# A change to a kernel

A Trainium2 kernel in raw Bass. Each change is traced through the code before it is run; then its result is given, and at the end why.

## The inputs

From the reference program:

~~~python
kernel_name = 'mk_seq_postln_d1_jaxref_r8_310f0e'
~~~

The reference program's inputs, by name, type and shape:

~~~text
L0_attn_x: float32 [16, 512, 128]
L0_attn_Wq: float32 [128, 128]
L0_attn_Wk: float32 [128, 128]
L0_attn_Wv: float32 [128, 128]
L0_attn_Wo: float32 [128, 128]
L0_attn_G1: float32 [128, 8]
L0_attn_G2: float32 [8, 128]
L0_attn_gamma: float32 [128]
L0_attn_beta: float32 [128]
L0_attn_theta: float32 [16, 1, 8]
L0_ffn_router_w: float32 [8, 128]
L0_ffn_rg: float32 [8, 128, 512]
L0_ffn_ru: float32 [8, 128, 512]
L0_ffn_rd: float32 [8, 512, 128]
L0_ffn_sg: float32 [128, 1024]
L0_ffn_su: float32 [128, 1024]
L0_ffn_sd: float32 [1024, 128]
~~~

## The kernel

This version passes the check below. Parts that the changes do not touch are left out, as marked.

~~~python
import concourse.bass as bass
from concourse import mybir
from contextlib import ExitStack
f32 = mybir.dt.float32
f32r = mybir.dt.float32r
bf16 = mybir.dt.bfloat16
i32 = mybir.dt.int32
u32 = mybir.dt.uint32
ALU = mybir.AluOpType
ACT = mybir.ActivationFunctionType
AX = mybir.AxisListType
P = 128
D = 128
B, S = 16, 512
NC = S // P
T = 64
NS = S // T - 1
H, HD = 16, 8
E, FR, FS = 8, 512, 1024
CAP = int(1.25 * B * S / E)
SLOTS = E * CAP
RW = D + 3
NT = B * S
NOWHERE = 4.0 * NT
CT = CAP // P
LATE = 3
NB = 6
DIRECT = 10
# ... lines 29 to 36 left out
def build(nc, x, wqk, wvg, g1t, g2, wo, gamma, beta, theta, rwt, rg, ru, rd, sg, su, sd, out):
# ... lines 38 to 40 left out
    with ctx:
        def sb(name, shape, dt=f32):
            return ctx.enter_context(nc.sbuf_tensor(name, shape, dt))
        def sem(name):
            return ctx.enter_context(nc.semaphore(name))
        xg_d = nc.dram_tensor("dispatched_rows", [SLOTS, RW], f32, kind="Internal").ap()
# ... lines 47 to 49 left out
        ident = sb("ident", [P, P])
        causal = sb("causal", [P, T])
        before = sb("before", [P, P], bf16)
# ... lines 53 to 61 left out
        empty = sb("empty", [P, CT * RW])
# ... lines 63 to 65 left out
        COARSE, FINE = S // 32, 32
        PARTS = 2 * (COARSE + FINE)
# ... lines 68 to 77 left out
        xin = sb("xin", [P, 2, NC, D])
        xb = sb("xb", [P, 2, NC, D])
        xhi = xgT_hi[:, 1, 0:2 * S].rearrange("p (i n) -> p i n", i=2)
        xlo = xgT_lo[:, 1, 0:2 * S].rearrange("p (i n) -> p i n", i=2)
        sq = sb("sq", [P, 2, S])
        QT = sb("QT", [P, 2, 2, 2, 2 * P])
        KT = sb("KT", [P, 2, 2, S])
# ... lines 85 to 87 left out
        VP = sb("VP", [P, 2, NC, 512])
# ... lines 89 to 99 left out
        s1 = sb("s1", [P, NC, D])
        before_f, g1t_s, g2_s = wv[:, 0], s1[0:8, 0], s1[0:8, 1]
        x1 = sb("x1", [P, 2, NC, RW])
        x1T = sb("x1T", [P, S])
# ... lines 104 to 148 left out
        x1t = sb("x1t", [P, 2, NC, D])
# ... lines 150 to 157 left out
        EB2 = ctx.enter_context(nc.psum_tensor("energy_banks", [P, 2, 512], f32))
        EG2 = ctx.enter_context(nc.psum_tensor("energy_and_gate_banks", [P, 2, 512], f32))
        banks = [ctx.enter_context(nc.psum_tensor(f"bank{i}", [P, 512], f32)) for i in range(4)]
        PB, OB, SBK, GB, UB = banks[0:2], EG2[:, 0], banks[2], EG2[:, 1], banks[3]
# ... lines 162 to 165 left out
        pe_xT = sem("x_transposed")
        pe_qk = sem("qk_projected")
        pe_vg = sem("vg_projected")
# ... lines 169 to 173 left out
        pe_x1T = sem("x1_transposed")
# ... lines 175 to 179 left out
        a_x1h = sem("x1hi_ready"); v_x1l = sem("x1lo_ready"); a_sf = sem("shared_silu"); v_h = sem("shared_hidden"); v_xs = sem("shared_added")
        pe_pos = sem("positions")
        a_xhi = sem("xhi_ready"); a_silu = sem("silu_ready"); a_v = sem("v_ready"); a_th = sem("gate_ready")
        a_kt = sem("kt_ready"); a_out = sem("out_copied"); a_x1T = sem("x1T_ready"); a_tw = sem("route_tanh")
        v_xlo = sem("xlo_ready"); v_qk = sem("qk_turned"); v_mask = sem("energies_masked"); v_S = sem("state_masked")
        v_y = sem("gated"); v_bn = sem("stats"); v_ag = sem("moments"); v_ve = sem("variance_eps"); v_ln = sem("ln_steps")
        v_x1 = sem("x1_ready"); v_lg = sem("logits_copied"); v_rt = sem("route_steps"); v_M = sem("choices_ready")
        v_gap = sem("gap_ready"); v_slot = sem("slots_ready"); v_pos = sem("positions_read")
        v_e0 = sem("first_expert_noted"); v_tok = sem("tokens_noted")
# ... lines 189 to 195 stand in the diff
        e_w = sem("e_weights_split"); s_ld = sem("shared_loaded"); sd_ld = sem("shared_down_loaded_again"); s_w = sem("shared_split")
        e_ix = sem("e_goal_steps"); e_goal = sem("e_goals")
# ... lines 198 to 203 left out
        def need(eng, s, value):
            if value > 0:
                eng.wait_ge(s, value)
        def last(n):
            return min(n, B - 1)
# ... lines 209 to 213 left out
        def shared_turn(b):
            if 2 <= b < DIRECT + 2:
                return b - 2
            return None
        def spare_turn(b, k):
            return 2 * (b - DIRECT - 2) + k
        def loads_of_q(b):
            return P * b + P // 2 if b >= 0 else 0
        def q_by_head(eng, par, g2, h, loaded):
            rows = slice(16 * h, 16 * h + 16)
            eng.dma_start(QM[rows, g2, :, :, h % 2].rearrange("p t c n -> p (t c) n"),
                          QT[rows, par, g2].rearrange("p t (c n) -> p (t c) n", c=2)).then_inc(loaded, 16)
        products = KT[:, 0].rearrange("p i (a b) -> p i a b", b=FINE)
        coarse = [sines[:, i, 0:2 * COARSE].rearrange("p (t a) -> p t a", t=2).unsqueeze(3).broadcast_to([P, 2, COARSE, FINE])
                  for i in (0, 1)]
        fine = [sines[:, i, 2 * COARSE:PARTS].rearrange("p (t b) -> p t b", t=2).unsqueeze(2).broadcast_to([P, 2, COARSE, FINE])
# ... lines 230 to 239 left out
        def masks_before_spare(b, k):
            if b == DIRECT + 2:
                return 8 * b + (3, 5)[k]
# ... lines 243 to 248 stand in the diff
            return SBK[:, P:P + 8 * NC]
# ... lines 250 to 257 left out
        SPARE, RELOADED, AGAIN = DIRECT, DIRECT + 1, DIRECT + 2
# ... lines 259 to 269 left out
        def _(sp):
# ... lines 271 to 291 left out
            xg_r = xg_d.rearrange("(e p j) d -> e p j d", e=E, p=P)
            def step(b, par):
# ... lines 294 to 315 left out
                if within(b, -1, 14):
# ... lines 317 to 319 left out
                    for g2 in (0, 1):
                        need(sp, pe_E, 8 * b + 4 * g2 + 4)
                        for h in range(4 if b == -1 else 8):
                            q_by_head(sp, 1 - par, g2, h, g_qm[g2])
                if b == B:
                    sp.wait_ge(pe_av, 4 * B)
                    keep_sum(SPARE, DIRECT)
                    sp.dma_start(sd_s, sd.rearrange("(f p) d -> p f d", p=P)).then_inc(sd_ld, 16)
                    load_weights(0, 0)
                if b == B + 1:
                    keep_sum(RELOADED, DIRECT + 1)
                    sp.wait_ge(g_sc, P * (B + 1))
                    load_rows(0, 0)
                    sp.wait_ge(e_ldx, 16)
                    load_rows(1, 1)
                    keep_sum(AGAIN, B - 2)
# ... lines 336 to 376 left out
        def _(gp):
# ... lines 378 to 417 left out
            g.iota(x1[:, 1, :, D], [[1, NC]], base=-S, channel_multiplier=NC,
# ... lines 419 to 422 left out
            g.tensor_tensor(wqk_lo, sq[:, 0], wqk_hi.bitcast(f32), ALU.subtract).then_inc(v_wq, 1)
# ... lines 424 to 432 stand in the diff
            gp.wait_ge(v_qk, 2)
            for g2 in (0, 1):
                for h in range(4, 8):
                    q_by_head(gp, 0, g2, h, g_q0[g2])
            xg_r = xg_d.rearrange("(e p j) d -> e p (j d)", e=E, p=P)
            gp.wait_ge(ld_w, 4 * 16)
            def step(b, par):
                f = b + 1
                def first_rstd(n):
# ... lines 442 to 454 stand in the diff
                                             oob_is_err=False).then_inc(g_sc, 16)
                if b in (1, 2):
                    gp.wait_ge(c_pool, 23)
                    gp.wait_ge(g_qm[1], loads_of_q(b))
                    for e in (range(2) if b == 1 else range(2, E)):
                        gp.dma_start(xg_r[e], empty[:]).then_inc(g_sc, 16)
                if 3 <= b < DIRECT + 2:
                    need(gp, pe_av, 4 * b + 1)
                    dispatch(b - 1, (0,))
                    need(gp, pe_S, NS * b + 4)
                    dispatch(b - 1, (1, 2, 3))
                    first_rstd(b)
                    need(gp, pe_S, NS * b + 6)
                    dispatch(b - 1, (4, 5, 6, 7))
# ... lines 469 to 500 left out
                elif b == B - 1:
# ... lines 502 to 507 left out
                    need(gp, pe_S, NS * b + 4)
                    dispatch(b - 1, (4, 5))
                    first_rstd(b)
                    need(gp, pe_av, 4 * b + 2)
                    dispatch(b - 1, (6,))
                    need(gp, pe_S, NS * b + 6)
# ... lines 514 to 519 stand in the diff
                                    ALU.pow).then_inc(g_r2, 1)
                if within(b, -1, 14):
                    need(gp, ld_x, 16 * (f + 1))
                    need(gp, v_ln, 8 * (f - 1))
                    g.tensor_tensor(xb[:, 1 - par], xin[:, 1 - par], bet[:].unsqueeze(1).broadcast_to([P, NC, D]),
                                    ALU.add).then_inc(g_xb, 1)
                if b == 0:
                    gp.wait_ge(s_ld, 48)
                    for i in range(3):
                        hi, lo = (ws_hi[:, i], ws_lo[:, i]) if i < 2 else (flat(sd_hi), flat(sd_lo))
                        g.tensor_copy(hi, sraw[i]).then_inc(s_w, 1)
# ... lines 531 to 537 stand in the diff
            def split(k, kp):
                for i in (0, 1):
# ... lines 540 to 542 left out
                    g.tensor_tensor(we_lo[:, kp, i], wraw[:, kp, i], we_hi[:, kp, i].bitcast(f32),
                                    ALU.subtract).then_inc(e_w, 1)
# ... lines 545 to 547 left out
            def step(e, par):
# ... lines 549 to 552 left out
                for n, (t0, cnt) in enumerate(GROUPS):
                    need(gp, e_y, 3 * e + n + 1)
                    for t in range(t0, t0 + cnt):
                        g.indirect_dma_start(out=sum_d, out_offset=bass.IndirectOffsetOnAxis(ap=goal_i[:, par, t:t + 1], axis=0),
                                             in_=ye[:, par, t, :], in_offset=None, bounds_check=NT - 1,
                                             oob_is_err=False, compute_op=ALU.add).then_inc(e_sc[par], 16)
# ... lines 559 to 569 left out
        def _(act):
# ... lines 571 to 578 left out
            def silu(f, par, i):
                need(act, pe_qk, 4 * f + i + 1)
                need(act, v_qk, 4 * f + i - 1)
                if f == 0 and i == 0:
                    act.wait_ge(v_wq, 1)
                a.activation(sq[:, i % 2], PB[i % 2][:], ACT.Silu).then_inc(a_silu, 1)
# ... lines 585 to 606 left out
            def hidden_hi(b, f, q=None):
                q = shared_turn(b) if q is None else q
                if q is not None:
# ... lines 610 to 613 left out
                    a.activation(hs_hi[:, f], sf[:, n % SF], ACT.Copy).then_inc(a_hh, 1)
            def copy_down(q):
                need(act, pe_dn, q + 1)
                need(act, pe_dT, q)
                a.activation(down_T(q), UB[:], ACT.Copy).then_inc(a_dT, 1)
# ... lines 619 to 628 stand in the diff
                def rows_hi():
                    need(act, a_x1T, b - 1)
                    a.activation(xhi[:, 1], x1T[:], ACT.Copy).then_inc(a_x1h, 1)
                def keys_by_token():
                    for i in (0, 1):
                        need(act, pe_kt, 2 * f + i + 1)
                        need(act, pe_S, NS * (f - 1))
                        a.activation(Kt[:, fp, 2 * i:2 * i + 2], PB[i][:].rearrange("p (c n) -> p c n", c=2),
                                     ACT.Copy).then_inc(a_kt, 1)
                def opening():
                    input_hi()
                    clear(q_space[:, 0:16 * P], 16 * P).then_inc(z_qm, 1)
                    act.wait_ge(v_ang, 1)
                    a.activation(sines[:], sines[:], ACT.Sin).then_inc(c_sin, 1)
                    act.wait_ge(ld_g, 3 * 16)
                    act.wait_ge(c_g, 1)
# ... lines 645 to 660 stand in the diff
                    silu(f, fp, 0)
                    if b == 0:
                        silu(f, fp, 1)
# ... lines 664 to 669 left out
                    if b == 0:
                        act.wait_ge(c_pool, 23)
                        a.activation(before[:], before_f, ACT.Copy).then_inc(a_bf, 1)
# ... lines 673 to 760 left out
                def last_block():
                    s0, s1 = spare_turn(b, 0), spare_turn(b, 1)
# ... lines 763 to 782 left out
            def second_choice(b, par):
                need(act, v_gap, b - 1)
                a.activation(x1[:, par, :, D + 2], gapr[:], ACT.Tanh, scale=0.5).then_inc(a_tw, 1)
# ... lines 786 to 789 left out
            def spread_silu(r, f):
                n = 8 * r + f
                need(act, pe_gt, n + 1)
                need(act, v_h, n - 1)
                if r == RELOADED and f == 0:
                    need(act, v_hl, 8 * RELOADED)
                a.activation(sf[:, f % 2], (GB[:], EB2[:, 0])[f % 2], ACT.Silu).then_inc(a_sf, 1)
            copy_down(SPARE)
            copy_out(B - 1, 3, 1)
# ... lines 799 to 819 stand in the diff
                need(act, m_x1T, n)
                a.activation(x1T[:], PB[1][:], ACT.Copy).then_inc(m_a, 1)
                need(act, m_a, n)
                need(act, pe_up, 8 * r)
                a.activation(xhi[:, 1], x1T[:], ACT.Copy).then_inc(a_x1h, 1)
            def step(e, par):
                def split(k, kp, groups):
                    for i in groups:
# ... lines 828 to 831 left out
                        a.activation(xgT_hi[:, kp, P * t0:P * (t0 + n)], PB[(3 * kp + i) % 2][:, 0:P * n],
                                     ACT.Copy).then_inc(e_hi, 1)
# ... lines 834 to 884 left out
        def _(dve):
# ... lines 886 to 888 left out
            def link(ins):
                n_c[0] += 1
                ins.then_inc(c_dve, 1)
                dve.wait_ge(c_dve, n_c[0])
# ... lines 893 to 908 left out
            for k, part in enumerate(TWO_PI):
                link(v.scalar_tensor_tensor(sines[:], turns[:], -part, angles if k == 0 else sines[:], ALU.mult, ALU.add))
            link(v.scalar_tensor_tensor(sines[:], shift_by[:], 6.283185307179586, sines[:], ALU.mult, ALU.add))
            v.tensor_scalar(sines[:], sines[:], PI_IN, -PI_IN, ALU.min, ALU.max).then_inc(v_ang, 1)
            dve.wait_ge(a_xhi, 1)
# ... lines 914 to 921 stand in the diff
                need(dve, a_silu, 4 * f + i + 1)
                need(dve, pe_av, 4 * (f - 1))
                if i < 2:
                    need(dve, g_qm[1], loads_of_q(f - 2))
# ... lines 926 to 930 left out
                v.tensor_tensor(dst, activated, angles, ALU.mult).then_inc(v_qk, 1)
            def mask(b, par, c):
                if within(b, 0, B - 1):
                    need(dve, pe_av, 4 * b + c - 1)
                    for i in (0, 1):
                        need(dve, pe_E, 8 * b + 2 * c + i + 1)
                        v.tensor_tensor(EM[:, c % 2, i].rearrange("p (r h) n -> p r h n", r=2),
                                        (EG2, EB2)[i][:, :, 0:4 * T].rearrange("p r (h n) -> p r h n", h=4),
                                        causal[:].unsqueeze(1).unsqueeze(1).broadcast_to([P, 2, 4, T]), ALU.mult).then_inc(v_mask, 1)
            def mask_state(b, k):
                if within(b, 0, B - 1) and k < NS:
                    need(dve, pe_S, NS * b + k + 1)
                    need(dve, pe_av, 4 * (b - 1) + (k + 1) // 2 + 1)
                    v.tensor_tensor(SM[:, k], SBK[:, 0:128], headmask[:].rearrange("p t n -> p (t n)"),
                                    ALU.mult).then_inc(v_S, 1)
            def shared_add(q, rows, bank=UB):
                if q <= SPARE:
                    need(dve, pe_dT, q + 1)
                else:
                    need(dve, pe_dn, q + 1)
                need(dve, xs_free, q + 1)
                v.tensor_tensor(xs[:, q % 2], rows, bank[:].rearrange("p (c d) -> p c d", c=NC), ALU.add).then_inc(v_xs, 1)
            def shared_hidden(b, f, q=None):
                q = shared_turn(b) if q is None else q
                if q is not None:
                    n = 8 * q + f
                    need(dve, a_sf, n + 1)
                    need(dve, pe_up, n + 1)
                    v.tensor_tensor(sf[:, n % SF], sf[:, n % SF], UB[:], ALU.mult).then_inc(v_h, 1)
            def hidden_lo(b, f, q=None):
                q = shared_turn(b) if q is None else q
                if q is not None:
                    n = 8 * q + f
                    need(dve, a_hh, n + 1)
                    v.tensor_tensor(hs_lo[f], sf[:, n % SF], hs_hi[:, f].bitcast(f32), ALU.subtract).then_inc(v_hl, 1)
            def moments(src, dst, n, s_bn, s_ag):
# ... lines 967 to 970 left out
                    v.bn_aggr(dst[:, c], st[:, c]).then_inc(s_ag, 1)
                need(dve, s_ag, 4 * n + 4)
            def scale_x1(b, buf):
                need(dve, g_r2, b)
                need(dve, g_sc, P * (b - 1))
                need(dve, sp_x1b, rows_stored(b - 1))
                for c in range(NC):
                    v.tensor_scalar(x1[:, buf, c, 0:D], s1[:, c], mv2[:, c, 0:1], rr[:, buf, 0, c:c + 1],
                                    ALU.subtract, ALU.mult).then_inc(v_x1, 1)
                v.tensor_scalar(x1[:, buf, :, D], x1[:, buf, :, D], 2.0 * S, None, ALU.add).then_inc(v_tok, 1)
            def gate_norm(b):
                need(dve, pe_wo, b)
                need(dve, a_th, 2 * b)
                v.scalar_tensor_tensor(y2[:].rearrange("p c d -> p (c d)"), th[:, (b - 1) % 2], 1.0, PB[0][:], ALU.add,
                                       ALU.mult).then_inc(v_y, 1)
            def gate_moments(b):
                need(dve, v_y, b)
                moments(y2, mv, 2 * (b - 1), v_bn, v_ag)
                v.tensor_scalar(ve[:], mv[:, :, 1], 4 * EPS, None, ALU.add).then_inc(v_ve, 1)
            def centre(b):
                for c in range(NC):
                    v.scalar_tensor_tensor(wv[:, c], y2[:, c], mv[:, c, 0:1], gam[:], ALU.subtract,
                                           ALU.mult).then_inc(v_ln, 1)
            def add_input(b):
                need(dve, v_ln, 8 * (b - 1) + 4)
                need(dve, g_xb, b)
                need(dve, g_r1, b)
                for c in range(NC):
                    v.scalar_tensor_tensor(s1[:, c], wv[:, c], rs[:, c:c + 1], xb[:, (b - 1) % 2, c], ALU.mult,
                                           ALU.add).then_inc(v_ln, 1)
            def second_moments(b):
                need(dve, v_ln, 8 * b)
                moments(s1, mv2, 2 * (b - 1) + 1, v_bn, v_ag)
                v.tensor_scalar(vq[:, 0], mv2[:, :, 1], EPS, None, ALU.add).then_inc(v_M2, 1)
            def mean_square(b):
                need(dve, v_M2, 3 * (b - 1) + 1)
                v.reciprocal(vq[:, 1], vq[:, 0]).then_inc(v_M2, 1)
                need(dve, v_M2, 3 * (b - 1) + 2)
                v.tensor_tensor(vq[:, 1], vq[:, 1], mv2[:, :, 1], ALU.mult).then_inc(v_M2, 1)
                need(dve, v_M2, 3 * (b - 1) + 3)
                v.tensor_scalar(vq[:, 1], vq[:, 1], EPS_RMS, None, ALU.add).then_inc(v_ve, 1)
            def copy_logits(b):
                need(dve, pe_lg, b - 1)
                v.tensor_copy(lg[:].rearrange("p c e -> p (c e)"), PB[1][:, 0:8 * NC]).then_inc(v_lg, 1)
            def two_best(b):
                R = 9 * (b - 2)
                need(dve, v_lg, b - 1)
                for c in range(NC):
                    v.max(m8[:, c], lg[:, c]).then_inc(v_rt, 1)
                need(dve, v_rt, R + 4)
                for c in range(NC):
                    v.max_index(ix8[:, c], m8[:, c], lg[:, c]).then_inc(v_rt, 1)
            def choices(b, par):
                R = 9 * (b - 2)
                v.tensor_tensor(gap[:], m8[:, :, 0], m8[:, :, 1], ALU.subtract).then_inc(v_rt, 1)
                need(dve, v_rt, R + 9)
                v.tensor_tensor(gapr[:], gap[:], rr[:, par, 1], ALU.mult).then_inc(v_gap, 1)
                v.tensor_copy(ixf[:].rearrange("p k c -> p c k"), ix8[:, :, 0:2]).then_inc(v_M, 1)
                need(dve, v_M, 6 * (b - 2) + 1)
                v.tensor_tensor(oh[:], iota8[:], ixf[:].rearrange("p k c -> p (k c)").unsqueeze(2).broadcast_to([P, 2 * NC, 8]),
                                ALU.is_equal).then_inc(v_M, 1)
                need(dve, v_M, 6 * (b - 2) + 2)
                v.tensor_tensor(mb[:], oh[:, 0:NC], oh[:, NC:2 * NC], ALU.add).then_inc(v_M, 1)
            def read_positions(b):
                need(dve, pe_pos, b - 1)
                posb = position_bank(b).rearrange("p (c e) -> p c e", c=NC)
                v.tensor_scalar(over[:], posb, float(CAP), FAR, ALU.is_ge, ALU.mult).then_inc(v_P, 1)
                v.tensor_tensor(slotv[:], posb, eoff[:], ALU.add).then_inc(v_pos, 1)
            def slots(b, par):
# ... lines 1040 to 1045 left out
                v.tensor_copy(x1[:, par, :, D + 1], ixf[:, 0]).then_inc(v_e0, 1)
                for k in (0, 1):
                    v.tensor_tensor(pick[:, NC * k:NC * (k + 1)], oh[:, NC * k:NC * (k + 1)], slotv[:],
                                    ALU.mult).then_inc(v_M, 1)
# ... lines 1050 to 1052 left out
                v.tensor_scalar(slot[:, par], slotf[:], float(SLOTS), None, ALU.min).then_inc(v_slot, 1)
            def step(b, par):
# ... lines 1055 to 1079 stand in the diff
                    if back:
                        gate_norm(b)
                    mask_state(b, 2)
                    mask(b, par, 1)
                    mask_state(b, 3)
# ... lines 1085 to 1151 left out
                def with_spare_pairs():
                    s0, s1 = spare_turn(b, 0), spare_turn(b, 1)
                    mask_state(b, 0)
                    if b == DIRECT + 2:
# ... lines 1156 to 1176 left out
                        two_best(b)
                        mask(b, par, 2)
                        mask_state(b, 5)
                        turn(f, fp, 2)
                        turn(f, fp, 3)
# ... lines 1182 to 1196 stand in the diff
                        scale_x1(b - 1, par)
                        mask_state(b, 2)
                        shared_hidden(b, s0, SPARE)
                        turn(f, fp, 0)
                        mask(b, par, 1)
# ... lines 1202 to 1209 left out
                        mask(b, par, 2)
                        mask_state(b, 5)
                        centre(b)
                        add_input(b)
                        two_best(b)
# ... lines 1215 to 1229 stand in the diff
                    shared_hidden(b, s0, SPARE)
                    scale_x1(b - 1, par)
                    mask_state(b, 2)
                    gate_norm(b)
                    shared_hidden(b, s1, SPARE)
# ... lines 1235 to 1256 stand in the diff
                    first_blocks()
                elif b < DIRECT + 2:
# ... lines 1259 to 1264 left out
            def spread_hidden(r, f):
                n = 8 * r + f
                need(dve, a_sf, n + 1)
                need(dve, pe_up, n + 1)
                if f == 0:
                    need(dve, pe_dn, r)
                v.tensor_tensor(hs[:, f], sf[:, f % 2], (UB[:], EB2[:, 1])[f % 2], ALU.mult).then_inc(v_h, 1)
# ... lines 1272 to 1308 stand in the diff
                def goals(k, kp):
                    need(dve, e_ldx, 16 * (k + 1))
                    v.tensor_scalar(second[:], xg[:, kp, :, D + 1], expert[:, 0:1], 2.0, ALU.is_equal,
                                    ALU.mult).then_inc(e_ix, 1)
                    need(dve, e_ix, 4 * k + 1)
                    v.scalar_tensor_tensor(second[:], second[:], 1.0, xg[:, kp, :, D + 2], ALU.subtract,
                                           ALU.mult).then_inc(e_ix, 1)
                    v.tensor_scalar(expert[:], expert[:], 1.0, None, ALU.add).then_inc(e_ix, 1)
                    need(dve, e_ix, 4 * k + 3)
                    v.tensor_scalar(share[:, kp], second[:], 0.5, 0.5, ALU.mult, ALU.add).then_inc(e_ix, 1)
# ... lines 1319 to 1418 left out
        def _(pe):
# ... lines 1420 to 1425 left out
            def project(f, i):
                bank = i % 2
# ... lines 1428 to 1433 stand in the diff
                        pe.wait_ge(a_g, 1)
# ... lines 1435 to 1441 left out
                three(PB[bank][:], wqk_hi[:, cols], wqk_lo[:, cols], xhi[:, 0], xlo[:, 0]).then_inc(pe_qk, 1)
            def down_by_column(q, parts):
                for f in parts:
# ... lines 1445 to 1449 left out
                    ins = t.matmul(UB[:], sd_lo[:, f], hs_hi[:, f], start=False, stop=(f == 7))
                    if f == 7:
                        ins.then_inc(pe_dn, 1)
            def down_back(q, bank):
                need(pe, a_dT, q + 1)
                for c in range(NC):
                    ins = t.transpose(bank[:, P * c:P * (c + 1)], down_T(q)[:, P * c:P * (c + 1)], ident[:])
# ... lines 1457 to 1477 left out
            def step(b, par):
# ... lines 1479 to 1533 left out
                def shared_up(f, q=None):
# ... lines 1535 to 1542 left out
                    three(UB[:], ws_hi[:, 1, ff], ws_lo[:, 1, ff], xhi[:, 1], xlo[:, 1]).then_inc(pe_up, 1)
# ... lines 1544 to 1555 left out
                def energies_and_state(c):
# ... lines 1557 to 1567 stand in the diff
                    if f == 0:
                        pe.wait_ge(v_wvg, 1)
                    for c in (0, 1):
                        tok = slice(P * (2 * i + c), P * (2 * i + c + 1))
                        ins = three_r(PB[i][:, 256 * c:256 * c + 256], tok)
                    ins.then_inc(pe_vg, 1)
                def keys_turned():
                    need(pe, v_qk, 4 * f + 4)
                    for i in (0, 1):
                        need(pe, a_v, 4 * f + 2 * i + 2)
                        need(pe, a_th, 2 * f + i + 1)
                        for c in (0, 1):
                            for half in (0, 1):
                                ins = t.transpose(PB[i][:, 256 * c + P * half:256 * c + P * half + P],
                                                  KT[:, fp, half, P * (2 * i + c):P * (2 * i + c + 1)], ident[:])
                        ins.then_inc(pe_kt, 1)
                def opening():
                    input_turned()
                    pe.wait_ge(ld_g, 3 * 16)
                    t.matmul(PB[1][:, 0:D], g1t_s, g2_s, start=True, stop=True).then_inc(c_g, 1)
                    pe.wait_ge(a_wq, 1)
                    pe.wait_ge(v_wq, 1)
                    for i in range(4):
# ... lines 1591 to 1599 stand in the diff
                    if back:
# ... lines 1601 to 1707 left out
                def last_block():
                    s0, s1 = spare_turn(b, 0), spare_turn(b, 1)
# ... lines 1710 to 1716 left out
                    turn_x1(b, par)
# ... lines 1718 to 1720 left out
                    states_and_out(2)
# ... lines 1722 to 1732 stand in the diff
                    first_blocks()
# ... lines 1734 to 1739 left out
            def turn_x1(b, par):
                need(pe, v_x1, 4 * (b - 1))
                need(pe, a_kt, 2 * last(b) + 2)
                need(pe, v_lg, b - 2)
                if b == B:
                    need(pe, v_pos, b)
                for c in range(NC):
                    ins = t.transpose(PB[1][:, P * c:P * (c + 1)], x1[:, par, c, 0:D], ident[:])
                ins.then_inc(pe_x1T, 1)
            def project_out(b):
# ... lines 1750 to 1754 left out
                for c in range(NC):
                    ins = t.matmul(PB[0][:, P * c:P * (c + 1)], oT[:, (b - 1) % 2, P * c:P * (c + 1)], wo_s[:],
                                   start=True, stop=True)
                ins.then_inc(pe_wo, 1)
            def logits(b):
                need(pe, a_x1T, b - 1)
                need(pe, a_silu, 4 * last(b + 1) + 2)
                for c in range(NC):
                    ins = t.matmul(PB[1][:, 8 * c:8 * c + 8], x1T[:, P * c:P * (c + 1)], rwt_s[:], start=True, stop=True)
# ... lines 1764 to 1773 stand in the diff
                mf = mb[:].rearrange("p c e -> p (c e)")
                for k in (1, 2, 3):
                    t.matmul(o[:, 8 * k:8 * NC], ones[:], mf[:, 0:8 * (NC - k)], start=False, stop=False,
                             skip_group_check=True)
                t.matmul(o, before[:], mf, start=False, stop=True).then_inc(pe_pos, 1)
# ... lines 1779 to 1786 left out
            def spread_pair(r, f):
                n = 8 * r + f
                ff = slice(P * f, P * (f + 1))
                if f == 0:
                    need(pe, a_x1h, r + 1)
                    need(pe, v_x1l, r + 1)
                if r == RELOADED and f < 2:
                    (need(pe, a_sf, n), need(pe, v_mask, 8 * B))[f]
                need(pe, a_sf, n - 1)
                three((GB[:], EB2[:, 0])[f % 2], ws_hi[:, 0, ff], ws_lo[:, 0, ff], xhi[:, 1], xlo[:, 1]).then_inc(pe_gt, 1)
                need(pe, v_h, n - 1)
                if f == 0:
                    if r == RELOADED:
                        need(pe, a_dT, r)
                    else:
                        need(pe, v_xs, r)
                three((UB[:], EB2[:, 1])[f % 2], ws_hi[:, 1, ff], ws_lo[:, 1, ff], xhi[:, 1], xlo[:, 1]).then_inc(pe_up, 1)
            def spread_down(r, cs):
                need(pe, v_h, 8 * r + 7)
                need(pe, sd_ld, 16)
                for c in cs:
                    for f in range(8):
                        if c == 0 and f == 7:
                            need(pe, v_h, 8 * (r + 1))
                        ins = t.matmul(UB[:, P * c:P * (c + 1)], hs[:, f, P * c:P * (c + 1)], sd_s[:, f],
                                       start=(f == 0), stop=(f == 7))
                if NC - 1 in cs:
                    ins.then_inc(pe_dn, 1)
            def turn_again(k, rows):
                need(pe, a_x1h, RELOADED + k)
                need(pe, v_x1l, RELOADED + k)
                for c in range(NC):
                    ins = t.transpose(OB[:, P * c:P * (c + 1)], rows[:, c, 0:D], ident[:])
                ins.then_inc(pe_again, 1)
            attend(B - 1, 1, 3)
# ... lines 1822 to 1844 stand in the diff
                need(pe, m_x1[1 - n % 2], 16 * ((n + 1) // 2 + 1))
                for c in range(NC):
                    ins = t.transpose(PB[1][:, P * c:P * (c + 1)], x1t[:, 1 - n % 2, c], ident[:])
                ins.then_inc(m_x1T, 1)
            def step(e, par):
                def turn_rows(k, kp, groups):
                    need(pe, e_ldx, 16 * (k + 1))
                    for i in groups:
# ... lines 1853 to 1855 left out
                        for c in range(n):
                            ins = t.transpose(PB[bank][:, P * c:P * (c + 1)], xg[:, kp, t0 + c, 0:D], ident[:])
                        ins.then_inc(e_xT, 1)
# ... lines 1859 to 1872 left out
                def down(n):
# ... lines 1874 to 1876 left out
                    for c in range(GROUPS[n][1]):
                        for f in range(4):
                            ins = t.matmul((OB, SBK)[hp][:, P * c:P * (c + 1)], he[:, hp, f, P * c:P * (c + 1)],
# ... lines 1880 to 1949 left out
~~~

## The check

Each version is built for the chip and then run in the instruction-level simulator with its race detector on. The run must end, and the outputs must be finite and agree with the reference within bounds. A version can fail by a data race, a semaphore race, a deadlock, NaN or inf, wrong values, a read of memory that it has not written, or a refusal by the build. The simulator fills memory that was never written with NaN and refuses most reads of bytes that still belong to an earlier tile.

## Change 1, to the kernel above

~~~diff
--- before.py
+++ after.py
@@ -189,7 +189,7 @@
         v_M2 = sem("mean_square_steps"); v_P = sem("slot_steps")
         g_xb = sem("x_beta"); g_r1 = sem("rstd1"); g_r2 = sem("rstd2")
         g_sc = sem("rows_dispatched")
-        g_prod = sem("table_products"); g_q0 = (sem("first_q_by_head_first"), sem("first_q_by_head_second")); g_qm = (sem("q_by_head_first"), sem("q_by_head_second"))
+        g_q0 = (sem("first_q_by_head_first"), sem("first_q_by_head_second")); g_qm = (sem("q_by_head_first"), sem("q_by_head_second"))
         sp_x1 = sem("sums_stored"); xs_free = sem("sums_kept")
         e_ld = sem("expert_weights_loaded"); e_ldx = sem("expert_rows_loaded"); e_xT = sem("e_transposed"); e_gt = sem("e_gate"); e_gu = sem("e_up"); e_dn = sem("e_down")
         e_hi = sem("e_xhi"); e_lo = sem("e_xlo"); e_silu = sem("e_silu"); e_h = sem("e_hidden"); e_y = sem("e_copied")
@@ -243,6 +243,8 @@
             return 8 * b + ((-1, 1) if b == B - 1 else (-1, 5))[k]
         def no_ffn(b):
             return DIRECT + 2 <= b < B
+        def input_bank(n):
+            return (UB if n == 1 else PB[0])[:]
         def position_bank(b):
             if no_ffn(b):
                 return (UB[:] if b < B - 1 else PB[1])[:, 0:8 * NC]
@@ -424,9 +426,6 @@
             g.memset(empty[:], 0.0).then_inc(c_pool, 1)
             gp.wait_ge(c_pool, 22)
             g.memset(empty[:].rearrange("p (j w) -> p j w", w=RW)[:, :, D:D + 1], NOWHERE).then_inc(c_pool, 1)
-            gp.wait_ge(c_sin, 1)
-            for i in (0, 1):
-                g.tensor_tensor(products[:, i], coarse[1][:, i], fine[0][:, i], ALU.mult).then_inc(g_prod, 1)
             gp.wait_ge(a_wvg, 1)
             g.tensor_tensor(wvg_lo, wvg_s, wvg_hi.bitcast(f32), ALU.subtract).then_inc(v_wvg, 1)
             gp.wait_ge(z_qm, 1)
@@ -442,13 +441,13 @@
                     need(gp, v_ve, 2 * n - 1)
                     g.tensor_tensor(rs[:], ve[:], minus_half[:, 0:NC], ALU.pow).then_inc(g_r1, 1)
                 def dispatch(n, js):
-                    need(gp, g_sc, P * (n - 1))
+                    need(gp, g_sc, P)
                     need(gp, v_slot, n - 1)
                     need(gp, v_e0, n - 1)
                     need(gp, v_tok, n - 1)
                     need(gp, a_tw, n - 1)
                     for j in js:
-                        if n == B - 1 and j == 3:
+                        if n == B - 1 and j == 4:
                             first_rstd(B)
                         g.indirect_dma_start(out=xg_d, out_offset=bass.IndirectOffsetOnAxis(ap=slot[:, n % 2, j:j + 1], axis=0),
                                              in_=x1[:, n % 2, j % NC, :], in_offset=None, bounds_check=SLOTS - 1,
@@ -514,6 +513,8 @@
                     dispatch(b - 1, (7,))
                 elif b > 0 and b < 3:
                     first_rstd(b)
+                if b == B - 1:
+                    dispatch(b, (0,))
                 if within(b, 1, B):
                     need(gp, v_ve, 2 * b)
                     g.tensor_tensor(rr[:, 1 - par], vq[:], minus_half[:].rearrange("p (a c) -> p a c", a=2),
@@ -531,7 +532,7 @@
                         gp.wait_ge(s_w, 2 * i + 1)
                         g.tensor_tensor(lo, sraw[i], hi.bitcast(f32), ALU.subtract).then_inc(s_w, 1)
                 if b >= B - 1:
-                    dispatch(b, range(2 * NC))
+                    dispatch(b, range(b == B - 1, 2 * NC))
             stage1(gp, step, range(-1, B + 2))
             gp.wait_ge(pe_vg, 2 * B)
             gp.wait_ge(pe_dn, SPARE + 1)
@@ -619,10 +620,10 @@
             def step(b, par):
                 f, fp = b + 1, 1 - par
                 front, core = within(b, -1, 14), within(b, 0, B - 1)
-                def input_hi():
-                    need(act, pe_xT, f + 1)
-                    need(act, pe_vg, 2 * f)
-                    a.activation(xhi[:, 0], PB[0][:], ACT.Copy).then_inc(a_xhi, 1)
+                def input_hi(n=f):
+                    need(act, pe_xT, n + 1)
+                    need(act, pe_vg, 2 * n)
+                    a.activation(xhi[:, 0], input_bank(n), ACT.Copy).then_inc(a_xhi, 1)
                 def rows_turned():
                     need(act, pe_x1T, b - 1)
                     a.activation(x1T[:], PB[1][:], ACT.Copy).then_inc(a_x1T, 1)
@@ -645,16 +646,17 @@
                     a.activation(wvg_s[:, D:2 * D], PB[1][:, 0:D], ACT.Copy).then_inc(a_g, 1)
                     act.wait_ge(a_g, 1)
                     a.activation(wvg_hi, wvg_s, ACT.Copy).then_inc(a_wvg, 1)
-                    for i in (0, 1, 2):
+                    for i in range(4):
                         silu(f, fp, i)
                     act.wait_ge(z_vp, 1)
                     values(f, fp, 0)
-                    silu(f, fp, 3)
                     values(f, fp, 1)
+                    input_hi(1)
                     keys_by_token()
                 def first_blocks():
-                    input_hi()
-                    if b == 0:
+                    if b > 0:
+                        input_hi()
+                    else:
                         clear(VP[:, 1].rearrange("p c n -> p (c n)"), 4 * 512).then_inc(z_vp, 1)
                     if b > 0:
                         copy_out(b - 1, 3, 1 - par)
@@ -799,21 +801,21 @@
             act.wait_ge(pe_again, 1)
             act.wait_ge(pe_up, 8 * RELOADED)
             a.activation(xhi[:, 1], OB[:], ACT.Copy).then_inc(a_x1h, 1)
+            for f in range(3):
+                spread_silu(RELOADED, f)
             act.wait_ge(pe_x1T, B - 1)
             a.activation(x1T[:], PB[1][:], ACT.Copy).then_inc(a_x1T, 1)
-            spread_silu(RELOADED, 0)
-            spread_silu(RELOADED, 1)
+            for f in range(3, 6):
+                spread_silu(RELOADED, f)
             second_choice(B, 0)
-            for f in range(2, 6):
-                spread_silu(RELOADED, f)
-            act.wait_ge(pe_x1T, B)
-            a.activation(x1T[:], PB[1][:], ACT.Copy).then_inc(a_x1T, 1)
             spread_silu(RELOADED, 6)
             spread_silu(RELOADED, 7)
-            second_choice(B + 1, 1)
             act.wait_ge(pe_again, 2)
             act.wait_ge(pe_up, 8 * AGAIN)
             a.activation(xhi[:, 1], OB[:], ACT.Copy).then_inc(a_x1h, 1)
+            act.wait_ge(pe_x1T, B)
+            a.activation(x1T[:], PB[1][:], ACT.Copy).then_inc(a_x1T, 1)
+            second_choice(B + 1, 1)
             for f in range(8):
                 spread_silu(AGAIN, f)
             def split_late(r, n):
@@ -914,8 +916,10 @@
             v.tensor_tensor(xlo[:, 0], PB[0][:], xhi[:, 0].bitcast(f32), ALU.subtract).then_inc(v_xlo, 1)
             dve.wait_ge(c_sin, 1)
             by_place = table[:].rearrange("p i (a b) -> p i a b", b=FINE)
+            def table_product(i):
+                link(v.tensor_tensor(by_place[:, i], coarse[0][:, i], fine[1][:, i], ALU.mult))
             def table_sum(i):
-                need(dve, g_prod, i + 1)
+                link(v.tensor_tensor(products[:, i], coarse[1][:, i], fine[0][:, i], ALU.mult))
                 link(v.tensor_tensor(table[:, i], table[:, i], KT[:, 0, i], ALU.add))
             def turn(f, fp, i):
                 dst = QT[:, fp, :, i] if i < 2 else KT[:, fp, i % 2]
@@ -1055,25 +1059,27 @@
                 f, fp = b + 1, 1 - par
                 front = within(b, -1, 14)
                 back, route = within(b, 1, B), within(b, 2, B + 1)
-                def input_lo():
-                    need(dve, a_xhi, f + 1)
-                    need(dve, pe_vg, 2 * f)
-                    v.tensor_tensor(xlo[:, 0], PB[0][:], xhi[:, 0].bitcast(f32), ALU.subtract).then_inc(v_xlo, 1)
+                def input_lo(n=f):
+                    need(dve, a_xhi, n + 1)
+                    need(dve, pe_vg, 2 * n)
+                    v.tensor_tensor(xlo[:, 0], input_bank(n), xhi[:, 0].bitcast(f32), ALU.subtract).then_inc(v_xlo, 1)
                 def rows_of_block_lo():
                     need(dve, a_x1h, b - 1)
                     v.tensor_tensor(xlo[:, 1], x1T[:], xhi[:, 1].bitcast(f32), ALU.subtract).then_inc(v_x1l, 1)
                 def opening():
-                    for i in (0, 1):
-                        link(v.tensor_tensor(by_place[:, i], coarse[0][:, i], fine[1][:, i], ALU.mult))
+                    table_product(0)
                     table_sum(0)
+                    table_product(1)
                     turn(f, fp, 0)
                     table_sum(1)
                     turn(f, fp, 1)
                     turn(f, fp, 2)
                     turn(f, fp, 3)
+                    input_lo(1)
                 def first_blocks():
                     mask_state(b, 0)
-                    input_lo()
+                    if b > 0:
+                        input_lo()
                     mask(b, par, 0)
                     mask_state(b, 1)
                     turn(f, fp, 0)
@@ -1182,15 +1188,16 @@
                         hidden_lo(b, s0, SPARE)
                         choices(b, par)
                         centre(b)
+                        shared_hidden(b, s1, SPARE)
                         add_input(b)
                         mask_state(b, 6)
-                        shared_hidden(b, s1, SPARE)
                         mask(b, par, 3)
                         read_positions(b)
                         second_moments(b)
                         mean_square(b)
                     else:
                         input_lo()
+                        slots(b - 1, 1 - par)
                         mask(b, par, 0)
                         mask_state(b, 1)
                         hidden_lo(b - 1, spare_turn(b - 1, 1), SPARE)
@@ -1215,15 +1222,15 @@
                         choices(b, par)
                         turn(f, fp, 3)
                         mask_state(b, 6)
-                        second_moments(b)
-                        mean_square(b)
                         shared_hidden(b, s1, SPARE)
                         mask(b, par, 3)
                         read_positions(b)
-                    slots(b, par)
+                        second_moments(b)
+                        mean_square(b)
                 def last_block():
                     s0, s1 = spare_turn(b, 0), spare_turn(b, 1)
                     mask_state(b, 0)
+                    slots(b - 1, 1 - par)
                     mask(b, par, 0)
                     mask_state(b, 1)
                     hidden_lo(b - 1, spare_turn(b - 1, 1), SPARE)
@@ -1235,22 +1242,21 @@
                     mask(b, par, 1)
                     mask_state(b, 3)
                     gate_moments(b)
+                    copy_logits(b)
                     hidden_lo(b, s0, SPARE)
-                    copy_logits(b)
                     mask_state(b, 4)
+                    two_best(b)
+                    choices(b, par)
+                    mask(b, par, 2)
+                    mask_state(b, 5)
                     centre(b)
                     add_input(b)
-                    mask(b, par, 2)
-                    mask_state(b, 5)
                     hidden_lo(b, s1, SPARE)
-                    two_best(b)
-                    choices(b, par)
                     mask_state(b, 6)
+                    read_positions(b)
                     mask(b, par, 3)
+                    slots(b, par)
                     second_moments(b)
-                    mean_square(b)
-                    read_positions(b)
-                    slots(b, par)
                 if b == -1:
                     opening()
                 elif b < 2:
@@ -1272,37 +1278,38 @@
             def rows_lo(r):
                 need(dve, a_x1h, r + 1)
                 v.tensor_tensor(xlo[:, 1], OB[:], xhi[:, 1].bitcast(f32), ALU.subtract).then_inc(v_x1l, 1)
+            rows_lo(RELOADED)
+            mean_square(B - 1)
+            gate_norm(B)
+            spread_hidden(RELOADED, 0)
+            gate_moments(B)
             scale_x1(B - 1, 0)
-            rows_lo(RELOADED)
-            gate_norm(B)
-            gate_moments(B)
-            spread_hidden(RELOADED, 0)
+            spread_hidden(RELOADED, 1)
+            centre(B)
+            spread_hidden(RELOADED, 2)
             copy_logits(B)
             two_best(B)
+            add_input(B)
+            spread_hidden(RELOADED, 3)
             choices(B, 0)
-            spread_hidden(RELOADED, 1)
-            centre(B)
-            add_input(B)
+            spread_hidden(RELOADED, 4)
             second_moments(B)
+            spread_hidden(RELOADED, 5)
             mean_square(B)
+            read_positions(B)
+            spread_hidden(RELOADED, 6)
+            slots(B, 0)
+            spread_hidden(RELOADED, 7)
+            scale_x1(B, 1)
             dve.wait_ge(m_x1[0], 16)
             shared_add(SPARE, x1t[:, 0], PB[0])
-            spread_hidden(RELOADED, 2)
-            read_positions(B)
-            slots(B, 0)
-            spread_hidden(RELOADED, 3)
-            spread_hidden(RELOADED, 4)
-            scale_x1(B, 1)
-            spread_hidden(RELOADED, 5)
-            spread_hidden(RELOADED, 6)
-            spread_hidden(RELOADED, 7)
+            rows_lo(AGAIN)
             copy_logits(B + 1)
             two_best(B + 1)
+            shared_add(RELOADED, x1t[:, 1])
             choices(B + 1, 1)
             read_positions(B + 1)
             slots(B + 1, 1)
-            rows_lo(AGAIN)
-            shared_add(RELOADED, x1t[:, 1])
             for f in range(8):
                 spread_hidden(AGAIN, f)
             def step(e, par):
@@ -1428,6 +1435,8 @@
                 if i == 0:
                     need(pe, a_xhi, f + 1)
                     need(pe, v_xlo, f + 1)
+                    if f == 1:
+                        need(pe, a_kt, 1)
                 elif i == 1:
                     need(pe, a_x1T, f - 2)
                     if f == 0:
@@ -1557,11 +1566,12 @@
                     if core:
                         energies(c)
                         state(c, 1)
-                def input_turned():
-                    need(pe, ld_x, 16 * (f + 1))
-                    need(pe, a_kt, 2 * f - 1)
+                def input_turned(n=f):
+                    need(pe, ld_x, 16 * (n + 1))
+                    if n > 1:
+                        need(pe, a_kt, 2 * n - 1)
                     for c in range(NC):
-                        ins = t.transpose(PB[0][:, P * c:P * (c + 1)], xin[:, fp, c], ident[:])
+                        ins = t.transpose(input_bank(n)[:, P * c:P * (c + 1)], xin[:, n % 2, c], ident[:])
                     ins.then_inc(pe_xT, 1)
                 def values_projected(i):
                     need(pe, a_silu, 4 * f + 3 + i)
@@ -1591,9 +1601,11 @@
                         project(f, i)
                     values_projected(0)
                     values_projected(1)
+                    input_turned(1)
                     keys_turned()
                 def first_blocks():
-                    input_turned()
+                    if b > 0:
+                        input_turned()
                     states_and_out(0)
                     project(f, 0)
                     energies_and_state(0)
@@ -1722,11 +1734,11 @@
                     down_by_column(SPARE, (2, 3))
                     energies_and_state(2)
                     down_by_column(SPARE, (4,))
+                    positions(b)
                     states_and_out(3)
                     down_by_column(SPARE, (5,))
                     energies_and_state(3)
                     down_by_column(SPARE, (6, 7))
-                    positions(b)
                 if b == -1:
                     opening()
                 elif b < 2:
@@ -1764,10 +1776,11 @@
                 ins.then_inc(pe_lg, 1)
             def positions(b):
                 need(pe, v_M, 6 * (b - 2) + 3)
-                need(pe, v_S, NS * (last(b) + 1))
                 if no_ffn(b):
                     need(pe, v_h, 8 * SPARE + spare_turn(b, 1) + 1)
                     need(pe, v_lg, b - 1)
+                else:
+                    need(pe, v_S, NS * (last(b) + 1))
                 o = position_bank(b)
                 t.matmul(o.rearrange("p (c e) -> p c e", c=NC), ones[:], seen[:].unsqueeze(1).broadcast_to([P, NC, 8]),
                          start=True, stop=False)
@@ -1822,23 +1835,26 @@
             pe.wait_ge(m_x1[1], 16)
             turn_again(0, x1t[:, 1])
             project_out(B)
+            for f in range(3):
+                spread_pair(RELOADED, f)
             turn_x1(B, 0)
-            spread_pair(RELOADED, 0)
+            spread_pair(RELOADED, 3)
             logits(B)
-            spread_pair(RELOADED, 1)
+            spread_pair(RELOADED, 4)
+            spread_pair(RELOADED, 5)
             positions(B)
             down_back(SPARE, PB[0])
-            for f in range(2, 6):
-                spread_pair(RELOADED, f)
-            turn_x1(B + 1, 1)
             spread_pair(RELOADED, 6)
             spread_pair(RELOADED, 7)
+            turn_again(1, x1[:, 0])
+            spread_down(RELOADED, (0, 1))
+            turn_x1(B + 1, 1)
+            spread_down(RELOADED, (2,))
             logits(B + 1)
-            spread_down(RELOADED, (0, 1))
+            spread_down(RELOADED, (3,))
+            spread_pair(AGAIN, 0)
             positions(B + 1)
-            turn_again(1, x1[:, 0])
-            spread_down(RELOADED, (2, 3))
-            for f in range(8):
+            for f in range(1, 8):
                 spread_pair(AGAIN, f)
             spread_down(AGAIN, (0, 1))
             def turn_late(n):
~~~

### Trace

1. The hunks in diff order:
   - Semaphores: `g_prod` is dropped.
   - `input_bank(n)` is new: `UB` for n=1, otherwise `PB[0]`.
   - Pool setup: the `products` multiply and its `c_sin` wait go.
   - `dispatch`: the `g_sc` wait changes from `P * (n - 1)` to `P`, and `first_rstd(B)` moves from j=3 to j=4.
   - Pool step B-1: `dispatch(b, (0,))` is issued before the `rr` power, and the later range starts at 1 there.
   - ACT: `input_hi(n)`, block 1's input copied in `opening`, silus regrouped, tail reordered (`sf`, `x1T`, `xhi`).
   - DVE: `table_product`, `table_sum`, `input_lo(1)`; `slots` moves into the next step; last block and tail reordered (`x1`, `slot`, `hs`, `mv2`).
   - PE: `project` gets `a_kt` 1 for f=1, `input_turned(n)`, `positions` waits altered and moved, tail reordered (`PB`, `UB`, `OB`).

2. Table products. Does anything still wait on `g_prod`? The only printed wait was in `table_sum`, and it is removed. The new producer is `link(v.tensor_tensor(products[:, i], ...))`, and `link` waits on `c_dve` before the add reads `KT[:, 0, i]`. `dve.wait_ge(c_sin, 1)` stands before it, so `sines` is ready. `turn(f, fp, 0)` writes QT only. `turn(…, 2)` writes KT after both sums. Each operand is SBUF and legal on VectorE. Closed by the link waits.

3. Block 1's input in UB. PE `input_turned(1)` waits `ld_x` 32 and transposes `xin[:, 1]` into UB. ACT `input_hi(1)` waits `pe_xT` 2 and `pe_vg` 2, and DVE `input_lo(1)` waits `a_xhi` 2 and `pe_vg` 2. `pe_vg` 2 is met by block 0's two value projections, so the previous readers of `xhi[:, 0]` and `xlo[:, 0]` are finished.
   - Does block 1's query projection overwrite PB[0] before the keys are copied? It waits `a_kt` 1, the copy of PB[0]. PB[1] is separate.
   - ACT runs `input_hi(1)` before `keys_by_token`, while PE has already issued the UB transposes before `keys_turned`. No cycle appears.
   - UB is first used by shared work at step 2, through `shared_turn(2)=0`, whose first gate projection needs later block data.

4. The `dispatch` count. The zero fill issues 2 + 6 = 8 DMAs of 16, giving 128 = P. Dispatch n=2 adds 8 × 16, giving 2P, and after dispatch n the total is nP.
   - Does P still order the fill before the scatters? Yes: n ≥ 2, and only fills were issued earlier, so P means every fill has landed. Closed for the fill.
   - What does the old P·(n-1) additionally provide? It held dispatch n until dispatch n-1 had completely landed, so its increments could not mix with those of n-1.

5. Who else waits on `g_sc` at an intermediate value? `scale_x1(b)` has `need(dve, g_sc, P * (b - 1))`. It writes `x1[:, buf]`, the buffer read by dispatch b-1. Worked at step 7: `scale_x1(6, par)` writes x1 buffer 1 and waits 5P = 640, meant as "dispatch 5 has landed".
   - Can dispatch 6 be in flight then? Pool at step 7 issues `dispatch(6, (0,))` after `pe_av` 29, then more after `pe_S` 7·7+4 = 53.
   - Its printed waits are g_sc P, `v_slot` 5, `v_e0` 5, `v_tok` 5 and `a_tw` 5. `v_tok` 5 and `a_tw` 5 are met in step 6; `v_slot` 5 and `v_e0` 5 come from `slots(6)`, whose place is left out.
   - `v_tok` 5 follows `scale_x1(5)`, whose wait is 4P, so by `v_tok` alone only dispatches up to 4 are known complete.
   - Unless `slots(6)` stands behind `scale_x1(6)`, dispatch 5 may still be missing increments while dispatch 6 adds some.

6. Does the DVE wait come before dispatch 6 is issued, by some other chain? The body of that ordinary step is left out, so the printed late steps are used. At b=13 (the `else` branch), DVE runs `input_lo`, `slots(12)`, `mask(b, par, 0)`, `mask_state(b, 1)`, then later `scale_x1(12, par)` with wait 11P.
   - Pool's dispatch 12 needs `v_slot` 11, which is raised by `slots(12)` ahead of that wait. Nothing printed makes Pool wait for `scale_x1(12)`.
   - `g_r2` runs the other way, from Pool to DVE. The Pool branch for b=13 is left out, so its pacing waits are unseen.

7. The last blocks, with printed code. `last_block` (b=15) runs `slots(14)`, then `scale_x1(14, par)` with wait 13P, then finally `slots(15)`. Pool at b=15 issues dispatch 14 and then `dispatch(b, (0,))`, n=15, which now waits only for P, `v_slot` 14, `v_tok` 14, `a_tw` 14.
   - In the tail, `scale_x1(B - 1, 0)` waits 14P, meaning dispatch 14 has landed. It comes after `slots(15)` on DVE, so dispatch 15 index 0 can already be in flight and add 16.
   - 14P can then be reached with one of dispatch 14's scatters outstanding: 13P + 7·16 + 16 = 14P. The write would go into x1 buffer 0, which dispatch 14 reads.
   - Before the change, dispatch 15 waited 14P itself, so the count was exact.

8. Does one Pool queue restore the order? The Trainium skill's DMA page says that two in-flight DMAs sharing a semaphore let later engine completions fill the count, and asks for one semaphore per in-flight slot. It also says DMAs on one queue are not ordered in completion. Elsewhere the kernel keeps to that: `e_sc[par]` and `m_x1` are split by parity, and SP waits `e_ldx` 16 before the second row load. The suspicion does not close. The unseen lines of `slots` could hold a wait, but no printed line does.

9. `mean_square(B - 1)` moved to the tail. `v_ve` stays in order: gate 29, square 30 in the tail, gate 31. Pool's `rr` for 15 needs `v_ve` 30, after `dispatch(15, (0,))`, which needs `slots(15)` from the last block. `first_rstd(16)` at j=4 needs 31, from `gate_moments(B)`, which stands before `scale_x1(15)` and depends only on `project_out(B)`. No cycle.

10. Tail on PE, ACT and DVE. `turn_x1(B, 0)` needs `v_x1` 60, met by `scale_x1(15)` after `spread_hidden(RELOADED, 0)`. `spread_pair(RELOADED, 3)` needs `v_h` 90, hidden 0 and 1, both before `copy_logits(B)`. ACT copies `x1T` after three silus, which PE has supplied. `spread_pair(AGAIN, 0)` needs `v_xs` 12, from `shared_add(RELOADED)`, which follows `copy_logits(B + 1)`; PE issues `logits(B + 1)` earlier. No cycle shows.

11. `positions` with `no_ffn(b)` drops its `v_S` wait. Its bank is then UB or PB[1], which `mask_state` does not read (that reads SBK), and it keeps `v_h` and `v_lg`. Moving `shared_hidden(b, s1, SPARE)` before `read_positions` supplies that `v_h`. Closed.

12. Weighing: the opening and tail reorderings close on printed waits. The relaxed `g_sc` wait leaves `scale_x1`'s intermediate threshold reachable by increments of two dispatches in flight, from the early steps up to the tail. The forecast is a semaphore race on `g_sc`. The associated overwrite of `x1` under a scatter is the same fault's second face. The remaining doubt is the unseen `slots` lines and the detector's treatment of one Pool queue.

Verdict before the run: it fails with a semaphore race (chance of passing: 27 in 100).

### Result

The version failed with a semaphore race.

~~~text
SemaphoreRace: DVE (I-6108) waits for semaphore $174 rows_dispatched >= 1408, which can be met by Pool (I-1180) (incremented it to 1296), Pool (I-1189) (incremented it to 1312), Pool (I-1200) (incremented it to 1328), Pool (I-1203) (incremented it to 1344), Pool (I-1206) (incremented it to 1360), Pool (I-1215) (incremented it to 1376), Pool (I-1224) (incremented it to 1392), Pool (I-1233) (incremented it to 1408) and also by Pool (I-1189) (incremented it to 1312), Pool (I-1200) (incremented it to 1328), Pool (I-1203) (incremented it to 1344), Pool (I-1206) (incremented it to 1360), Pool (I-1215) (incremented it to 1376), Pool (I-1224) (incremented it to 1392), Pool (I-1233) (incremented it to 1408), Pool (I-1247) (incremented it to 1424): on hardware the wait may pass after either.
~~~

## Trying a fix

Step 5 of the trace found this. In the message the waiter is `scale_x1(12, par)` at 11P = 1408; 1296 to 1408 are dispatch 11's increments, and 1424 is the first of dispatch 12, released by the relaxed `need(gp, g_sc, P)`. Dispatch n must follow all landings of n-1.

~~~diff
--- before.py
+++ after.py
@@ -442,5 +442,5 @@
                     g.tensor_tensor(rs[:], ve[:], minus_half[:, 0:NC], ALU.pow).then_inc(g_r1, 1)
                 def dispatch(n, js):
-                    need(gp, g_sc, P)
+                    need(gp, g_sc, P * (n - 1))
                     need(gp, v_slot, n - 1)
                     need(gp, v_e0, n - 1)
~~~

Every increment of dispatch n again follows the 8 of dispatch n-1, so each P * (b - 1) threshold in `scale_x1` is exact, the tail's 14P included. The early `dispatch(b, (0,))` waits only for scatters already issued on Pool, so no cycle arises. The moved `slots`, the UB input bank and the reordered tail stay. Their left-out waits could still hide a second race, which is the main remaining risk. Chance of passing: 79 in 100.

The patched version passed the check.

The run confirms that restoring the wait removes the race; the patched version was not run on a chip. The patch cures the fault. It gives up the overlap of successive dispatches and keeps the rest of the change. "Dispatch n must follow all landings of n-1" holds for this one shared semaphore up to n = 16, because `scale_x1(n)` waits for `P * (n - 1)`; placing dispatch n after that DVE wait would be no weaker, since the wait itself must cover those landings. No printed wait but dispatch 17's own counts 16P, so for n = 17 the counts do not need that order. A semaphore per parity, with the waits counted anew, would allow the overlap. "waits only for scatters already issued" is false: `v_slot`, `v_e0`, `v_tok` and `a_tw` are waited for too.

## Why change 1 failed

An increment that a wait does not count is safe when ordered after that wait, or after all the increments it counts. Before the change the second held: Pool's own wait for P * (n - 1) stood ahead of each batch. For dispatch 12 against the wait of `scale_x1(12)` the relaxed line left neither.

A chip could be harmed: the Trainium skill's DMA page says a later DMA's engine completions can fill a shared count, so `x1[:, 1]` could be overwritten under a scatter still reading it (not run).

The trace in hindsight. Steps 4 to 6 decided it; step 6 names the very wait, dispatch 12 against `scale_x1(12)` at 11P = 1408. Its doubt about the left-out Pool branch for b=13 is settled by the message, as is step 8's about hidden waits in `slots`.

Step 7, dispatch 15 "now waits only for P, `v_slot` 14, `v_tok` 14, `a_tw` 14": false, it also waits for `v_e0` 14; that does not hold it behind `scale_x1(B - 1, 0)`. Step 9, "depends only on `project_out(B)`": false, `gate_norm` also waits `need(dve, a_th, 2 * b)`, 32 here. Step 11, "Moving `shared_hidden(b, s1, SPARE)` before `read_positions`": false, it already stood before it. Step 12, "from the early steps up to the tail": unproved; step 5's case of 640 rested on left-out DVE lines, and the message names 1408 alone. Step 7's tail case at 1792 was not shown by a run; the restored wait removes it in the patched version.

To carry over. When a producer's wait on its own DMA semaphore is relaxed, check every other engine's wait on an intermediate count of that semaphore: unless something else holds back the next batch, its increments can meet that count.
